# A change to a kernel

A Trainium2 kernel in Tile for eight cores. Each change is traced through the code before it is run; then its result is given, and at the end why.

## The reference

~~~python
import numpy as np
import jax
import jax.numpy as jnp
def _softmax(x, axis=-1):
    return jax.nn.softmax(x, axis=axis)
def _gelu(x):
    return jax.nn.gelu(x, approximate=True)
def _silu(x):
    return jax.nn.silu(x)
def _sigmoid(x):
    return jax.nn.sigmoid(x)
def _layernorm(x, axis=-1, eps=1e-5):
    m = jnp.mean(x, axis=axis, keepdims=True)
    v = jnp.var(x, axis=axis, keepdims=True)
    return (x - m) / jnp.sqrt(v + eps)
def _scatter_add(tgt, idx, src, axis=0):
    return tgt.at[idx].add(src)
def _segment_sum(src, seg, n):
    return jax.ops.segment_sum(src, seg, n)
kernel_name = 'mk_adj_preln_d1_adj_512_4799a3'
def setup_float32(seed: int = 0):
    np.random.seed(seed)
    _w = jnp.asarray
    def _rec_inputs():
        import jax
        import jax.numpy as jnp
        _gk = jax.random.key(0)
        x = -0.0002928 + 1 * jax.random.normal(jax.random.fold_in(_gk, 1), (8192, 512), jnp.float32)
        _a = jax.random.bernoulli(jax.random.fold_in(_gk, 2), 0.000488281, (8192, 8192))
        _a = jnp.logical_or(_a, jnp.swapaxes(_a, -1, -2))
        _a = jnp.logical_or(_a, jnp.eye(8192, dtype=bool))
        _af = _a.astype(jnp.float32)
        _af = _af * jax.random.uniform(jax.random.fold_in(_gk, 3), (8192, 8192), jnp.float32, 0.05, 5.41998)
        adj = _af
        return x, adj
    x, adj = _rec_inputs()
    def _L0_gnn_setup():
        import jax, jax.numpy as jnp
        import numpy as np
        N = 8192
        D = 512
        EPS = 1e-12
        key = jax.random.key(0)
        k1, k2 = jax.random.split(key)
        cur = jax.random.normal(k1, (N, D), dtype=jnp.float32)
        incidence_m = jax.random.normal(k2, (N, N), dtype=jnp.float32)
        return {'cur': cur, 'incidence_m': incidence_m}
    _L0_gnn_all = _L0_gnn_setup()
    _L0_gnn_in = {k: v for k, v in _L0_gnn_all.items() if k in ()}
    del _L0_gnn_all
    return {
        "x": x,
        "adj": adj,
    }
def reference_float32(x, adj):
    import jax
    import jax.numpy as jnp
    def _L0_gnn_ref(cur, incidence_m):
        import jax, jax.numpy as jnp
        import numpy as np
        N = 8192
        D = 512
        EPS = 1e-12
        mask = incidence_m > 0
        head = jax.lax.stop_gradient(mask.astype(incidence_m.dtype))
        head = head / jnp.maximum(jnp.sqrt(jnp.sum(head * head, axis=-1, keepdims=True)), EPS)
        inc = incidence_m + head
        edge_fea = inc @ cur
        edge_degree = jnp.sum(inc, axis=-1, keepdims=True)
        return edge_fea / edge_degree
    h = jnp.maximum(_layernorm(x, axis=-1), 0.0)
    x = x + _L0_gnn_ref(h, adj)
    return x
_drawn_inputs = setup_float32
def setup_float32(seed=0):
    import zlib
    import numpy as np
    out = dict(_drawn_inputs(seed))
    spreads = {}
    factors = {}
    for name, (base, spread) in spreads.items():
        noise = np.random.default_rng([zlib.crc32(name.encode()), seed]).standard_normal(out[name].shape)
        drawn = base * np.exp(spread * noise) if base else spread * noise
        out[name] = jnp.asarray(drawn.astype(out[name].dtype))
    for name, factor in factors.items():
        out[name] = (out[name] * factor).astype(out[name].dtype)
    return out
def setup_inputs():
    return {k: jnp.asarray(v).astype(jnp.bfloat16) for k, v in setup_float32(0).items()}
def reference(**inputs):
    out = reference_float32(**{k: v.astype(jnp.float32) for k, v in inputs.items()})
    return jax.tree.map(lambda v: v.astype(jnp.bfloat16), out)
~~~

## The kernel

This version passes the check below.

~~~python
import concourse.bass as bass
from concourse import mybir
AF = mybir.ActivationFunctionType
ALU = mybir.AluOpType
BF = mybir.dt.bfloat16
F16 = mybir.dt.float16
F32 = mybir.dt.float32
U32 = mybir.dt.uint32
ET = mybir.EngineType
GROUPS = [list(range(8))]
NB = 8
def input_shard_spec():
    return {
        "x": (("core_a", "core_b", "hbm"), None),
        "adj": (("core_a", "core_b", "hbm"), None),
    }
def kernel(tc, ins, outs):
    nc = tc.nc
    x, adj, out = ins["x"], ins["adj"], outs[0]
    adj_v = adj[:, :].rearrange("(i m c e) (r q f) -> m e q c i r f", i=4, m=4, c=32, e=2, r=8, q=4)
    out_v = out[:, :].rearrange("(r i m c e) d -> m e i c r d", r=8, i=4, m=4, c=32, e=2)
    x_v = x[:, :].rearrange("(i m c e) d -> m i c e d", i=4, m=4, c=32, e=2)
    with (
        tc.sbuf_pool(name="one", bufs=1) as one,
        tc.sbuf_pool(name="work", bufs=2) as wk,
        tc.psum_pool(name="ps", bufs=2) as pp,
    ):
        nc.scalar.preload_act_table_set("sqrt_and_others")
        xs = one.tile([128, 8, 512], BF, name="xs")
        A, S, SQ, RP, DEG, AT, PS = {}, {}, {}, {}, {}, {}, {}
        tiny = one.tile([128, 1], F32, name="tiny")
        nc.vector.memset(tiny[:], -1.1754944e-38)
        epsc = one.tile([128, 1], F32, name="epsc")
        nc.vector.memset(epsc[:], 1e-5)
        half = one.tile([128, 1], F32, name="half")
        nc.vector.memset(half[:], 4096.0)
        Bq = one.tile([128, 128], BF, name="Bq")
        nc.gpsimd.memset(Bq[:], 1.0)
        for q in range(4):
            v = Bq[32 * q:32 * q + 32, :].rearrange("p (b i) -> p b i", b=4)
            nc.gpsimd.affine_select(out=v, in_=v, compare_op=ALU.is_equal, fill=0.0, base=0,
                                    pattern=[[0, 4], [-1, 32]], channel_multiplier=1)
        sel = one.tile([128, 2, 4], F32, name="sel")
        nc.vector.memset(sel[:], 0.0)
        for q in range(4):
            nc.vector.memset(sel[32 * q:32 * q + 32, :, q:q + 1], 1.0)
        Ht = [one.tile([128, 8, 512], BF, name=f"H{t}") for t in range(8)]
        def load(b, eng):
            if b not in A:
                A[b] = wk.tile([128, 4, 8, 256], BF, name="a", bufs=3)
            for i in range(4):
                for q in range(4):
                    eng.dma_start(out=A[b][32 * q:32 * q + 32, i], in_=adj_v[b // 2, b % 2, q, :, i])
        def flat(b, i):
            return A[b][:, i].rearrange("p r f -> p (r f)")
        def junk():
            return pp.tile([128, 2048], F32, name="junk", bufs=1)
        def sign(b, i, cnt):
            nc.scalar.activation(junk()[:], flat(b, i), AF.Sign, bias=tiny[:], accum_out=cnt[:, i:i + 1])
        def dve_count(b, i, cnt):
            j = wk.tile([128, 2048], BF, name="hd", bufs=3)
            nc.vector.tensor_scalar(out=j[:], in0=flat(b, i), scalar1=0.0, scalar2=0.0, op0=ALU.is_gt, op1=ALU.add,
                                    accum_out=cnt[:, i:i + 1])
            nc.vector.tensor_scalar(out=cnt[:, i:i + 1], in0=cnt[:, i:i + 1], scalar1=2.0, scalar2=-2048.0,
                                    op0=ALU.mult, op1=ALU.add)
        def count_cast(cnt):
            ch = wk.tile([128, 4], F16, name="ch")
            nc.vector.tensor_copy(out=ch[:], in_=cnt[:])
            return ch
        def count_mm(b, ch):
            pc = pp.tile([128, 4], F32, name="pc", bufs=1)
            nc.tensor.matmul(pc[:], Bq[:], ch[:], start=True, stop=True)
            SQ[b] = wk.tile([128, 4], F32, name="sq", bufs=3)
            nc.scalar.activation(SQ[b][:], pc[:], AF.Sqrt, bias=half[:], scale=0.5)
        def recip_s(b):
            S[b] = wk.tile([128, 4], F32, name="s", bufs=3)
            nc.vector.tensor_scalar(out=S[b][:], in0=SQ[b][:], scalar1=1e-12, scalar2=None, op0=ALU.max)
            nc.vector.reciprocal(S[b][:], S[b][:])
        def asum(b, i):
            if i == 0:
                RP[b] = wk.tile([128, 4], F32, name="rp", bufs=3)
            nc.scalar.activation(junk()[:], flat(b, i), AF.Copy, accum_out=RP[b][:, i:i + 1])
        HD = {}
        def p_head(b, m):
            HD[b, m] = hd = wk.tile([128, 4, 8, 64], BF, name="hd", bufs=3)
            for i in range(4):
                nc.vector.tensor_scalar(out=hd[:, i], in0=A[b][:, i, :, 64 * m:64 * m + 64], scalar1=0.0,
                                        scalar2=S[b][:, i:i + 1], op0=ALU.is_gt, op1=ALU.mult)
        def p_add(b, m):
            hd = HD[b, m]
            nc.vector.tensor_tensor(out=hd[:], in0=A[b][:, :, :, 64 * m:64 * m + 64], in1=hd[:], op=ALU.add)
        def p_tr(b, m):
            AT[b, m] = wk.tile([128, 8, 128], U32, name="AT", bufs=9)
            nc.vector.transpose(out=AT[b, m][:].rearrange("p r (i c) -> p i r c", i=4),
                                in_=HD.pop((b, m))[:].bitcast(U32))
        def mm(b, m, e, d0=0, d1=512):
            if m == 0 and e == 0 and (b, d0) not in PS:
                PS[b, d0] = pp.tile([128, 512], F32, name="ps", bufs=2)
            for r in range(8):
                w = AT[b, m][:, r, :].bitcast(BF).rearrange("p (i e) -> p i e", e=2)
                nc.tensor.matmul(PS[b, d0][:, :d1 - d0], w[:, :, e], Ht[2 * m + e][:, r, d0:d1],
                                 start=(m + e + r == 0), stop=(m == 3 and e == 1 and r == 7))
        def deg_prep(b):
            hl2 = wk.tile([128, 2, 4], BF, name="hl2")
            nc.vector.tensor_copy(out=hl2[:, 0, :], in_=RP[b][:])
            nc.vector.tensor_tensor(out=hl2[:, 1, :], in0=RP[b][:], in1=hl2[:, 0, :], op=ALU.subtract)
            return hl2
        def deg_mm(b, hl2):
            pd = pp.tile([128, 2, 4], F32, name="pd", bufs=1)
            nc.tensor.matmul(pd[:].rearrange("p a b -> p (a b)"), Bq[:], hl2[:].rearrange("p a b -> p (a b)"),
                             start=True, stop=True)
            return pd
        def deg_fin(b, pd):
            dj = wk.tile([128, 2, 4], F32, name="dj")
            d1 = wk.tile([128, 1], F32, name="d1")
            deg = wk.tile([128, 1], F32, name="deg")
            nc.vector.tensor_tensor_reduce(out=dj[:, 0, :], in0=SQ[b][:], in1=sel[:, 0, :],
                                           scale=1.0, scalar=0.0, op0=ALU.mult, op1=ALU.add, accum_out=d1[:])
            nc.vector.tensor_tensor_reduce(out=dj[:], in0=pd[:], in1=sel[:],
                                           scale=1.0, scalar=d1[:], op0=ALU.mult, op1=ALU.add, accum_out=deg[:])
            nc.vector.reciprocal(deg[:], deg[:])
            DEG[b] = deg
        def fin(b, d0=0, d1=512):
            n = d1 - d0
            o = wk.tile([128, n], BF, name=f"o{n}")
            nc.vector.scalar_tensor_tensor(out=o[:], in0=PS[b, d0][:, :n], scalar=DEG[b][:], in1=xs[:, b, d0:d1],
                                           op0=ALU.mult, op1=ALU.add)
            recv = wk.tile([128, 8, n], BF, name="recv")
            with tc.collective(replica_groups=GROUPS, sems=1, shared_outs=[recv[:]]) as cc:
                inc = cc.remote_dma_broadcast_einops(recv[:], o[:], remote_sem=cc.sems[0],
                                                     repeat="R p f -> S p R f")
                cc.wait_inc(cc.sems[0], inc, acquire=[recv[:]])
            eng = nc.sync if b >= 6 else nc.gpsimd
            for i in range(4):
                eng.dma_start(out=out_v[b // 2, b % 2, i][:, :, d0:d1], in_=recv[32 * i:32 * i + 32])
        with tc.manual_schedule(engines={ET.PE, ET.DVE, ET.Activation, ET.SP}):
            for m in range(0, 4, 2):
                for i in range(4):
                    nc.sync.dma_start(
                        out=xs[32 * i:32 * i + 32, 2 * m:2 * m + 4, :].rearrange("c (m e) d -> c m (e d)", m=2),
                        in_=x_v[m:m + 2, i].rearrange("m c e d -> c m (e d)"))
            load(0, nc.sync)
            load(1, nc.sync)
            st = one.tile([128, 8, 6], F32, name="st")
            mv = one.tile([128, 8, 2], F32, name="mv")
            rstd = one.tile([128, 8], F32, name="rstd")
            A[2] = wk.tile([128, 4, 8, 256], BF, name="a", bufs=3)
            hl = A[2][:].rearrange("p i (e x r) f -> p (i e) x (r f)", e=2, x=2)[:, :, 0]
            ev = []
            def at(t, f, *args):
                ev.append((t, len(ev), f, args))
            def run():
                for _, _, f, args in sorted(ev, key=lambda v: v[:2]):
                    f(*args)
                ev.clear()
            CNT, HL2 = {}, {}
            def warm(n):
                PS[1, 0] = pp.tile([128, 512], F32, name="ps", bufs=2)
                for _ in range(n):
                    nc.tensor.matmul(PS[1, 0][:], Bq[:], xs[:, 0, :], start=True, stop=True)
            def do_sign(b, i, on_dve=False):
                if i == 0:
                    CNT[b] = wk.tile([128, 4], F32, name="cnt", bufs=3)
                (dve_count if on_dve else sign)(b, i, CNT[b])
            def do_count(b):
                count_mm(b, count_cast(CNT.pop(b)))
                recip_s(b)
            def do_deg_prep(b):
                HL2[b] = deg_prep(b)
            def do_deg(b):
                deg_fin(b, deg_mm(b, HL2.pop(b)))
            def piece(t, b, m):
                at(t, p_head, b, m)
                at(t + 2.2, p_add, b, m)
                at(t + 4.6, p_tr, b, m)
            def piece_now(t, b, m):
                at(t, p_head, b, m)
                at(t + 0.001, p_add, b, m)
                at(t + 0.002, p_tr, b, m)
            for t in range(8):
                nc.vector.bn_stats(out=st[:, t, :], in_=xs[:, t, :])
            for t in range(8):
                nc.vector.bn_aggr(out=mv[:, t, :], in_=st[:, t, :])
            do_sign(0, 0)
            nc.scalar.activation(rstd[:], mv[:, :, 1], AF.Sqrt, bias=epsc[:])
            do_sign(0, 1, True)
            nc.vector.reciprocal(rstd[:], rstd[:])
            for t in range(8):
                nc.vector.tensor_scalar(out=hl[:, t, :], in0=xs[:, t, :], scalar1=mv[:, t, 0:1],
                                        scalar2=rstd[:, t:t + 1], op0=ALU.subtract, op1=ALU.mult)
            with tc.collective(replica_groups=GROUPS, sems=8, shared_outs=[h[:] for h in Ht]) as cc:
                def send(t):
                    nc.vector.tensor_scalar(out=hl[:, t, :], in0=hl[:, t, :], scalar1=0.0, scalar2=None, op0=ALU.max)
                    inc = cc.remote_dma_broadcast_einops(Ht[t][:], hl[:, t, :], remote_sem=cc.sems[t],
                                                         repeat="R p f -> S p R f")
                    cc.wait_inc(cc.sems[t], inc, acquire=[Ht[t][:]])
                at(19, do_sign, 0, 2)
                at(20.5, do_sign, 0, 3, True)
                at(21.5, do_count, 0)
                for i in range(3):
                    at(21.9 + 2 * i, do_sign, 1, i)
                at(22.7, p_head, 0, 0)
                for t in range(6):
                    at(23.8 + 0.2 * t, send, t)
                at(25, p_add, 0, 0)
                at(26.2, p_tr, 0, 0)
                at(27.3, send, 6)
                at(27.4, send, 7)
                at(27.5, do_sign, 1, 3, True)
                at(27.6, load, 2, nc.sync)
                at(22.5, warm, 15)
                run()
            piece_now(28.5, 0, 1)
            at(31.6, do_count, 1)
            for k, (m, b) in enumerate(((0, 1), (1, 1), (2, 0), (2, 1), (3, 0), (3, 1))):
                piece_now(32.4 + 3.6 * k, b, m)
            at(28.5, mm, 0, 0, 0)
            at(32.4, mm, 0, 0, 1)
            at(35, mm, 1, 0, 0)
            at(37, mm, 1, 0, 1)
            for t in range(2, 8):
                for b in range(2):
                    at(39 + 4.2 * (t - 2) + 2.1 * b, mm, b, t // 2, t % 2)
            for i in range(4):
                at(32 + 2 * i, asum, 0, i)
                at(40 + 2 * i, asum, 1, i)
                at((48, 50, 52, 57)[i], do_sign, 2, i)
                at(60 + 2 * i, do_sign, 3, i)
            at(50, load, 3, nc.sync)
            at(59.3, do_count, 2)
            at(68, do_count, 3)
            for b in range(2):
                at(48 + b, do_deg_prep, b)
                at(62.5 + 0.3 * b, do_deg, b)
            def T(b):
                return 65.7 + 16.8 * (b - 2)
            for b in range(2, NB):
                for m in range(4):
                    if b == 2 and m < 2:
                        piece_now(60 + 3.6 * m, b, m)
                    else:
                        piece(T(b) - 12 + 4.2 * m if b > 2 else 60 + 3.6 * m, b, m)
                    if b < NB - 1:
                        for e in range(2):
                            at(T(b) + 4.2 * m + 2.1 * e, mm, b, m, e)
                    else:
                        for e in range(2):
                            for d in range(2):
                                at(T(b) + 8.4 * d + 2.1 * m + 1.05 * e, mm, b, m, e, 256 * d, 256 * d + 256)
                for i in range(4):
                    at((T(b) + 0.8 if b < NB - 1 else T(b) - 8) + 2 * i, asum, b, i)
                    if b >= 4:
                        at(T(b) - 26 + 2 * i, do_sign, b, i)
                if b >= 4:
                    at(T(b) - 14.5, do_count, b)
                    at(T(b) - 45, load, b, nc.sync)
                at(T(b) + (10 if b < NB - 1 else 1), do_deg_prep, b)
                at(T(b) + (14.6 if b < NB - 1 else 3), do_deg, b)
            for b in range(NB - 1):
                at(T(b + 1) + 0.3 if b > 0 else 63.6, fin, b)
            at(T(NB - 1) + 8.5, fin, NB - 1, 0, 256)
            at(T(NB - 1) + 17, fin, NB - 1, 256, 512)
            run()
~~~

## The check

Each version is built for the chip and then run in the instruction-level simulator with its race detector on. The run must end, and the outputs must be finite and agree with the reference within bounds. A version can fail by a data race, a semaphore race, a deadlock, NaN or inf, wrong values, a read of memory that it has not written, or a refusal by the build. The simulator fills memory that was never written with NaN and refuses most reads of bytes that still belong to an earlier tile. Tile gives a tile its slot at its first write; tiles of one tag take their slots in the order in which the code first writes them, while other ready work may be reordered; a deadlock over slots is found when the kernel is built. The race detector takes semaphore waits and drains, with what follows from them, as order. Queue order serves between TensorE's matmuls and transposes, except in the row-tile case below; on another engine it does not order a compute instruction's write after an earlier compute instruction's read, whatever the distance. It also counts as data races, when nothing orders them, two engines on one PSUM bank and 32-partition quadrant, reads included; two matmuls from different row tiles of one tiling mode into one bank and quadrant; and two Pool instructions in which different Q7 cores both read or both write the same 16 partitions, the cores being counted from each operand's start partition. A wait on an engine's compute instruction covers its earlier compute instructions. Most reads of SBUF or PSUM bytes last written under another tensor's name are refused, padding included.

## Change 1, to the kernel above

~~~diff
--- before.py
+++ after.py
@@ -162,9 +162,14 @@
                 if i == 0:
                     CNT[b] = wk.tile([128, 4], F32, name="cnt", bufs=3)
                 (dve_count if on_dve else sign)(b, i, CNT[b])
+            def do_count_cast(b):
+                CNT[b] = count_cast(CNT[b])
+            def do_count_mm(b):
+                count_mm(b, CNT.pop(b))
+                recip_s(b)
             def do_count(b):
-                count_mm(b, count_cast(CNT.pop(b)))
-                recip_s(b)
+                do_count_cast(b)
+                do_count_mm(b)
             def do_deg_prep(b):
                 HL2[b] = deg_prep(b)
             def do_deg(b):
@@ -198,42 +203,43 @@
                 at(20.5, do_sign, 0, 3, True)
                 at(21.5, do_count, 0)
                 for i in range(3):
-                    at(21.9 + 2 * i, do_sign, 1, i)
+                    at((21.4, 24, 26)[i], do_sign, 1, i)
                 at(22.7, p_head, 0, 0)
-                for t in range(6):
-                    at(23.8 + 0.2 * t, send, t)
-                at(25, p_add, 0, 0)
-                at(26.2, p_tr, 0, 0)
-                at(27.3, send, 6)
-                at(27.4, send, 7)
-                at(27.5, do_sign, 1, 3, True)
-                at(27.6, load, 2, nc.sync)
+                at(23.8, send, 0)
+                at(24, send, 1)
+                at(26.6, do_sign, 1, 3, True)
+                at(27.8, do_count_cast, 1)
+                at(27.9, p_add, 0, 0)
+                at(29.0, p_tr, 0, 0)
+                at(29.1, do_count_mm, 1)
+                at(34.1, load, 2, nc.sync)
                 at(22.5, warm, 15)
+                piece_now(30.1, 1, 0)
+                for t in range(2, 8):
+                    at(27.95 if t < 4 else 34.0, send, t)
+                at(30.4, mm, 0, 0, 0)
+                at(32.5, mm, 0, 0, 1)
                 run()
-            piece_now(28.5, 0, 1)
-            at(31.6, do_count, 1)
-            for k, (m, b) in enumerate(((0, 1), (1, 1), (2, 0), (2, 1), (3, 0), (3, 1))):
-                piece_now(32.4 + 3.6 * k, b, m)
-            at(28.5, mm, 0, 0, 0)
-            at(32.4, mm, 0, 0, 1)
-            at(35, mm, 1, 0, 0)
-            at(37, mm, 1, 0, 1)
-            for t in range(2, 8):
+            for k, (m, b) in enumerate(((1, 0), (1, 1), (2, 0), (2, 1), (3, 0), (3, 1))):
+                piece_now(35 + 3.6 * k, b, m)
+            for m in range(4):
                 for b in range(2):
-                    at(39 + 4.2 * (t - 2) + 2.1 * b, mm, b, t // 2, t % 2)
+                    for e in range(2):
+                        if m + b > 0:
+                            at(30.4 + 8.4 * m + 4.2 * b + 2.1 * e, mm, b, m, e)
             for i in range(4):
                 at(32 + 2 * i, asum, 0, i)
                 at(40 + 2 * i, asum, 1, i)
-                at((48, 50, 52, 57)[i], do_sign, 2, i)
+                at((48, 50, 52, 58)[i], do_sign, 2, i, i == 3)
                 at(60 + 2 * i, do_sign, 3, i)
             at(50, load, 3, nc.sync)
-            at(59.3, do_count, 2)
+            at(59.6, do_count, 2)
             at(68, do_count, 3)
             for b in range(2):
                 at(48 + b, do_deg_prep, b)
                 at(62.5 + 0.3 * b, do_deg, b)
             def T(b):
-                return 65.7 + 16.8 * (b - 2)
+                return 64.2 + 16.8 * (b - 2)
             for b in range(2, NB):
                 for m in range(4):
                     if b == 2 and m < 2:
~~~

### Trace

1. The diff, hunk by hunk.
 - Hunk 1 splits `do_count` into `do_count_cast` (`CNT[b]` becomes the F16 `ch` tile, tag `ch`, 2 slots) and `do_count_mm` (PSUM `pc`, then `SQ`, `S`).
 - Hunk 2, inside the collective, moves the batch 1 signs to 21.4, 24, 26 and 26.6 (the last on DVE). It sends t=0,1 at 23.8/24, t=2,3 at 27.95 and t=4..7 at 34.0, and moves `load 2` to 34.1. Piece (1,0) and `mm 0,0,0` / `mm 0,0,1` now run inside the collective. Tags touched include `hd`, `AT`, `ps` and `a`, and the `Ht` tiles are touched too.
 - Outside, six pieces start at 35 + 3.6k, and the matmuls of batches 0 and 1 at 30.4 + 8.4m + 4.2b + 2.1e. The sign (2,3) goes to DVE at 58, and `do_count 2` to 59.6.
 - `T(b)` starts at 64.2, not 65.7, so everything keyed to T is 1.5 earlier.

2. Does the split count lose or misuse a tile? `do_sign(1, 0)` at 21.4 creates `CNT[1]`; `do_count(0)` at 21.5 pops only key 0. The columns of `CNT[1]` are written at 21.4, 24, 26 (ACT) and 26.6 (DVE), all before the cast at 27.8. `CNT[1]` then holds `ch`, popped at 29.1 by `count_mm(b, CNT.pop(b))`. No other `ch` comes between, and there are two slots. The matmul operands keep their types, BF and F16, with N=4. `recip_s(1)` comes at 29.1, ahead of `p_head(1,0)` at 30.1, which reads `S[1]`.

3. Are all pieces and matmuls still there once? Pieces: (0,0) by hand, (1,0) inside, and six from the list (m,b) = (1,0), (1,1), (2,0), (2,1), (3,0), (3,1). That is 8. Matmuls: 16 for batches 0 and 1, with m+b=0 skipped outside because both e values were issued inside. The zeroing flag falls on m=e=r=0 and that group is first for each batch: 30.4 for b=0, 34.6 for b=1. No count is off.

4. Does each matmul follow its transpose in the code? `AT[0,0]` 29.0 against 30.4. `AT[1,0]` 30.102 against 34.6. `AT[0,1]` 35.002 against 38.8. `AT[0,2]` 42.202 against 47.2. `AT[1,3]` 53.002 against 59.8. Batch 2: `AT` at 60.002, 63.602, 71.8, 75.4 against 64.2, 68.4, 72.6, 76.8. Batches from 3 on move rigidly with T. Every lookup finds its key and every read has a writer.

5. Is `Ht[0]` read before the remote data lands? `mm(0,0,0)` at 30.4 comes after `send(0)` at 23.8, whose last line is `cc.wait_inc(cc.sems[t], inc, acquire=[Ht[t][:]])`. `mm(0,0,1)` reads `Ht[1]`, acquired at 24. Each t has its own semaphore, so increments of one cannot satisfy another's wait. The new point is a read of a shared output before the `with` closes; the acquire is per tile, so the order is on the printed lines. The Trainium skill does not say how the collective closes.

6. Could that early read hang the cores? PE waits at 30.4 for all cores' t=0. That send needs DVE to reach 23.8: the normalise, then `p_head(0,0)` at 22.7, which needs `S[0]` from count 0. Count 0's matmul is at 21.5 on PE, ahead of the wait. The sends for t=4..7 at 34.0 follow piece (1,0), which needs `S[1]`, from `pc` at 29.1, still ahead of 30.4 on PE. So nothing DVE needs before its last send sits behind PE's wait. No cycle, with the same code on each core.

7. `hl` lies in `A[2]`. Does `load 2` overwrite it early? The last sends sort at 34.0 and the load at 34.1; the load writes the same tile object, so Tile tracks it as a write after the DVE writes and broadcast reads. First use of batch 2 data is the sign at 48.

8. Slots of tag `a`, three of them. Batch 3 (load at 50) takes batch 0's, last read by `p_add(0,3)` at 49.401. Batch 4 loads at T(4)-45 = 97.8-45 = 52.8, yet `p_head(1,3)` reads `A[1]` at 53.0 and `p_add` at 53.001. Does SP now wait on later-listed DVE work in a cycle? SP waits for the release of `A[1]`; DVE's (1,3) piece needs only `A[1]`, `S[1]`, an `hd` and an `AT` slot, none fed by `load 4`. DVE first needs batch 4 data at its 83.3 count, through ACT's signs, and reads `A[4]` itself in its 85.8 head. SP holds nothing else behind it that DVE or ACT needs first: `load 5` is at 69.6. So the wait resolves. The old timing had this inversion too, with `load 5` at 71.1 and `p_add(2,3)` at 73.0, so listing a load ahead of the slot's last reader is buildable.

9. `hd`, three slots, in-order DVE. Early: the junk tiles of (0,1) and (0,3), then hd(0,0) from 22.7 to 29.0, junk (1,3) at 26.6, hd(1,0) at 30.1; at most two live. At 58 the DVE count of (2,3) finds the pieces up to 53.002 finished. The tight place: (2,2) lives 67.2–71.8, (3,0) 69–73.6, (2,3) 70.8–75.4, which is three. The next head, (3,1), is at 73.2, when (2,2) is gone: three again. (3,2) at 77.4 finds (3,0) and (2,3) gone. A fourth live tile would have stopped DVE; it never occurs.

10. `AT`, nine slots: batches 0 and 1 use eight and `AT[2,0]` the ninth. `AT[2,1]` at 63.602 needs the first one released, by the matmul at 32.5. `AT[3,0]` is the twelfth and needs three released, the third at 40.9. PE is well ahead.

11. `ps`, two banks: warm takes `PS[1,0]` at 22.5 and `PS[0,0]` comes at 30.4. `PS[2,0]` at 64.2 gets the bank of `fin(0)` at 63.6, which has `DEG[0]` from 62.5 and the last matmul at 57.7. `fin(1)` at 64.5 follows the matmul at 61.9. PSUM banks total 4+2+1+1 = 8, unchanged.

12. Small tags. `SQ[3]` at 68 needs `SQ[0]`, freed at 62.5. `do_count(3)` at 68 precedes `p_head(3,0)` at T(3)-12 = 69, a gap of 1 that is narrow but in order. `do_count(2)` at 59.6 follows the sign at 58 and precedes the head at 60. `asum(2)` ends at 71.0, before the prep at 74.2.

13. Is the DVE count equal to the ACT one? Entries are non-negative, so Sign with the tiny bias gives ±1, summing to 2c-2048; `dve_count` computes exactly that, and even integers within 2048 are exact in F16.

14. Weighing: no fault found. The riskiest access is the read of `Ht[0]`/`Ht[1]` inside the open collective, closed by the per-tile `acquire` in `send`; next is `load 4` listed ahead of `A[1]`'s last reader, which resolves without a cycle. The forecast is a pass, with the remaining doubt on how the collective treats an inner read.

Verdict before the run: it passes the check (chance of passing: 82 in 100).

### Result

The version passed the check.

## Why change 1 passed

A near version gave wrong values:

~~~text
AssertionError: relative error 3.151841e-01 > 2e-2
assert 0.31518412219783726 < 0.02
~~~

From that version to this one:

~~~diff
--- before.py
+++ after.py
@@ -204,5 +204,5 @@
                 at(21.5, do_count, 0)
                 for i in range(3):
-                    at(21.9 + 2 * i, do_sign, 1, i)
+                    at((21.4, 24, 26)[i], do_sign, 1, i)
                 at(22.7, p_head, 0, 0)
                 at(23.8, send, 0)
@@ -213,9 +213,9 @@
                 at(29.0, p_tr, 0, 0)
                 at(29.1, do_count_mm, 1)
-                at(28.3, load, 2, nc.sync)
+                at(34.1, load, 2, nc.sync)
                 at(22.5, warm, 15)
                 piece_now(30.1, 1, 0)
                 for t in range(2, 8):
-                    at(30.05 if t == 2 else 34.0, send, t)
+                    at(27.95 if t < 4 else 34.0, send, t)
                 at(30.4, mm, 0, 0, 0)
                 at(32.5, mm, 0, 0, 1)
~~~

The place most easily broken is the shared tile `A[2]`. `hl` is a view of it, and `load(2)` fills the same tile with adjacency rows. `run()` sorts events by time, so the times in `at(...)` fix the order in which the code writes these accesses. Tile follows that written order and does not judge which data was meant.

Here the last sends carry 34.0 and `at(34.1, load, 2, nc.sync)` comes after them. Every in-place max on `hl[:, t, :]` and every broadcast that reads it is therefore traced first, and the load waits for them.

The near version had `at(28.3, load, 2, nc.sync)`, with send 2 at 30.05 and sends 3 to 7 at 34.0. Six of the eight sends then followed the load, so they took adjacency values and broadcast them as `Ht[2]` to `Ht[7]`. The accesses were ordered, so no race was reported. The values were finite but wrong, which fits the relative error of 0.315. The max leaves non-negative adjacency unchanged, so batch 2's own matrix likely survived. The message names no tensor; the cause follows from the code. The moved signs do not touch `hl`. Moving the load alone was not run.

The early matmuls are safe because `acquire=[Ht[t][:]]` makes later reads of that tile wait for its count.

On a chip. No chip run of this version is shown, and a pass in the simulator leaves that open.

The trace in hindsight. The forecast was right. Step 7 decided it: it identifies `hl` as lying in `A[2]` and compares 34.0 with 34.1, the very order that the near version broke. Step 14 ranks the read of `Ht[0]` and `Ht[1]` and the place of `load 4` as the riskiest points and leaves out step 7's overlap, where the near version failed. The pass settles step 14's doubt about reading a shared output inside the open collective, and step 8's claim that listing `load 4` at 52.8, before the piece at 53.0, builds without a deadlock. Step 8 leaned partly on the earlier kernel having a like inversion.

To carry over. When a reschedule moves loads or sends and a staging view shares a tile with a later load, check that every reader and in-place writer of the view sorts before that load; Tile keeps whatever order is written between such conflicting accesses to one tile, so a mistake there can give wrong values and no race.
